# A change to a kernel

A Trainium2 kernel in raw Bass. Each change is traced through the code before it is run; then its result is given, and at the end why.

## The inputs

From the reference program:

~~~python
kernel_name = 'mk_decoder_preln_d1_seqx_r4_f9f6ab'
~~~

The reference program's inputs, by name, type and shape:

~~~text
x: float32 [8, 256, 256]
ctx_1024: float32 [8, 256, 256]
L0_attn_Wq: float32 [256, 256]
L0_attn_bq: float32 [256]
L0_attn_Wk: float32 [256, 256]
L0_attn_bk: float32 [256]
L0_attn_Wv: float32 [256, 256]
L0_attn_bv: float32 [256]
L0_attn_Wo: float32 [256, 256]
L0_attn_bo: float32 [256]
L0_xattn_Wq: float32 [256, 256]
L0_xattn_Wk: float32 [256, 256]
L0_xattn_Wv: float32 [256, 256]
L0_xattn_Wfc: float32 [256, 256]
L0_ffn_gamma: float32 [256]
L0_ffn_beta: float32 [256]
L0_ffn_Wg: float32 [8, 256]
L0_ffn_W1: float32 [8, 256, 1024]
L0_ffn_b1: float32 [8, 1024]
L0_ffn_W2: float32 [8, 1024, 256]
L0_ffn_b2: float32 [8, 256]
~~~

## The kernel

This version passes the check below. Parts that the changes do not touch are left out, as marked.

~~~python
import concourse.bass as bass
from concourse import mybir
from contextlib import ExitStack
NTOK = 2048
D = 256
F = 1024
E = 8
NI = 16
G = 256
NT = 23
NA = 2 * NT
NROW = NTOK + 128
CONSTS = {}
_at = 0
for _name, _n in (("ident", 128), ("lower", 128), ("ones", 128), ("block", 128), ("head", 8),
                  ("iotas", 128), ("iotaa", NA), ("tri", 64), ("thr", 8), ("tok1", 16),
                  ("iotae", 8), ("iotag", NT), ("m01", 2), ("spare", 1)):
    CONSTS[_name] = (_at, _at + _n)
    _at += _n
NCONST = _at
class Queue:
    def __init__(self, sem):
        self.sem = sem
        self.count = 0
        self.items = []
    def __call__(self, fn, *waits):
        self.count += 1
        self.items.append((fn, waits, (self.sem, 1)))
        return (self.sem, self.count)
    def dma(self, fn, slot, *waits):
        slot[1] += 16
        self.items.append((fn, waits, (slot[0], 16)))
        return (slot[0], slot[1])
    def wait(self, *waits):
        self.items.append((None, waits, None))
    def run(self, eng):
        met = []
        for fn, waits, inc in self.items:
            for sem, value in waits:
                if not any(s is sem and v >= value for s, v in met):
                    eng.wait_ge(sem, value)
                    met = [(s, v) for s, v in met if s is not sem] + [(sem, value)]
            if fn is not None:
                fn(eng).then_inc(*inc)
class Bank:
    def __init__(self, ap):
        self.ap = ap
        self.read = ()
def decoder_layer(nc, x, ctx_in, ctxT, aw, ab, awo, abo, xw, xwqT, xfc, ff, b1, b2, gb, wg, consts, out):
# ... lines 50 to 54 left out
    ALU = mybir.AluOpType
    ACT = mybir.ActivationFunctionType
    X = mybir.AxisListType.X
    P = 128
    with ExitStack() as top:
        phase = ExitStack()
        top.enter_context(phase)
        def sem(name):
            return top.enter_context(nc.semaphore(name))
        def sb(name, shape, dt=fp32, where=top):
            return where.enter_context(nc.sbuf_tensor(name, shape, dt))
        pe, act, dve, pool, sp = (Queue(sem(n)) for n in ("s_pe", "s_act", "s_dve", "s_pool", "s_sp"))
        def slot(name):
            return [sem(name), 0]
        banks = [Bank(top.enter_context(nc.psum_tensor(f"bank{i}", [P, 512], fp32))) for i in range(8)]
        logits = banks[7]
        turn = [0]
        def bank():
            b = banks[turn[0] % 7]
            turn[0] += 1
            return b
        xn_d = nc.dram_tensor("xn_rows", [NTOK, D], fp32, kind="Internal").ap()
        cs = sb("cs", [P, NCONST])
        eps = sb("eps", [P, 4])
# ... lines 79 to 86 left out
        def const(name):
            a, b = CONSTS[name]
            return cs[:, a:b]
        ident = const("ident")
        def pa(name, shape, dt=fp32):
            return sb(name, shape, dt, phase)
        xin = pa("xin", [P, NI, D])
        cin = [pa(f"cin{k}", [P, 2, D]) for k in range(3)]
        cT = [pa(f"cT{k}", [P, 2, 256]) for k in range(3)]
# ... lines 96 to 113 left out
        xT_l = [pa(f"xT_l{k}", [P, 2, 256], f32r) for k in range(2)]
        tq = pa("tq", [P, 512])
        tk = pa("tk", [P, 2, D])
        phq = [pa(f"phq{k}", [P, 2, 256]) for k in range(2)]
        phk = [pa(f"phk{k}", [P, 2, D]) for k in range(2)]
        va = [pa(f"va{k}", [P, 2, 2, 132]) for k in range(2)]
        kvb = [pa(f"kvb{k}", [P, 2, 136]) for k in range(2)]
        rn = pa("rn", [P, 2, 16])
# ... lines 122 to 128 left out
        x2T_l = [pa(f"x2T_l{k}", [P, 2, 256], f32r) for k in range(2)]
        cT_h = [pa(f"cT_h{k}", [P, 2, 256], f32r) for k in range(2)]
        cT_l = [pa(f"cT_l{k}", [P, 2, 256], f32r) for k in range(2)]
        junk = pa("junk", [P, D])
        vsb = [pa(f"vsb{k}", [P, 2, D]) for k in range(2)]
# ... lines 134 to 144 left out
        mv = [[pa(f"mv{k}{n}", [P, 2, 2]) for k in range(2)] for n in range(3)]
        rs = [[pa(f"rs{k}{n}", [P, 8]) for k in range(2)] for n in range(5)]
        T = {}
        dc = [slot(f"d_c{k}") for k in range(3)]
        dct = [slot(f"d_ct{k}") for k in range(3)]
        def load_ctx(b):
            k = b % 3
            T["c", b] = sp.dma(lambda e: e.dma_start(cin[k][:, :, :],
                                                     ctx_in[b * 256:(b + 1) * 256, :].rearrange("(i p) d -> p i d", p=P)),
                               dc[k], *T.get(("cin_free", k), ()))
            T["ct", b] = sp.dma(lambda e: e.dma_start(cT[k][:, :, :],
                                                      ctxT[:, b * 256:(b + 1) * 256].rearrange("(j p) n -> p j n", p=P)),
                                dct[k], *T.get(("cTb_free", k), ()))
        def load_w(q, dst, src, name):
            return q.dma(lambda e: e.dma_start(dst[:, :, :], src.rearrange("(j p) n -> p j n", p=P)), slot(name))
        t_x = []
        for q in range(4):
            def load_x(e, q=q):
                return e.dma_start(xin[:, 4 * q:4 * q + 4, :],
                                   x[q * 512:(q + 1) * 512, :].rearrange("(i p) d -> p i d", p=P))
            t_x.append(sp.dma(load_x, slot(f"d_x{q}")))
            if q == 0:
                t_cs = sp.dma(lambda e: e.dma_start(cs[:, :], consts), slot("d_cs"))
                t_aw = load_w(act, aw_f, aw, "d_aw")
                t_ab = act.dma(lambda e: e.dma_start(ab_f[:, :], ab.partition_broadcast(2)), slot("d_ab"))
                load_ctx(0)
                t_xw = load_w(act, xw_f, xw, "d_xw")
                t_fc = load_w(sp, xfc_f, xfc, "d_fc")
                t_xq = load_w(sp, xqT_f, xwqT, "d_xq")
                t_wo = load_w(sp, awo_f, awo, "d_wo")
                load_ctx(1)
            if q == 1:
                t_gb = sp.dma(lambda e: e.dma_start(xnT_sb[:, :, :], gb), slot("d_gb"))
                t_wg = load_w(sp, wg_f, wg, "d_wg")
                load_ctx(2)
        t_z = pool(lambda e: e.memset(zero[:, :], 0.0))
        t_ep = pool(lambda e: e.memset(eps[:, 0:1], -0.5))
        t_on = pool(lambda e: e.memset(one_f[:, :], 1.0))
        t_va = [pool(lambda e, k=k: e.memset(va[k][:, :, :, 128:129], 1.0)) for k in range(2)]
        pool(lambda e: e.memset(eps[:, 1:2], -1.0))
        t_m1 = pool(lambda e: e.memset(eps[:, 2:3], 1.0))
        t_sp = act.dma(lambda e: e.dma_start(out[NTOK:NROW, :], zero[:, :]), slot("d_sp"), t_z)
        one = dve(lambda e: e.tensor_copy(one_r[:, :], one_f[:, :]), t_on)
        def split(q_h, q_l, h, l, src, *w):
            th = q_h(lambda e: e.tensor_copy(h, src), *w)
            tl = q_l(lambda e: e.tensor_tensor(l, src, h.bitcast(fp32), ALU.subtract), th)
            return th, tl
        def norm1(b):
            k = b % 2
            for i in range(2):
                dve(lambda e, i=i: e.bn_stats(st[0][k][:, i, :], xin[:, 2 * b + i, :]), t_x[b // 2])
            for i in range(2):
                t = dve(lambda e, i=i: e.bn_aggr(mv[0][k][:, i, :], st[0][k][:, i, :]), (dve.sem, dve.count - 1))
            t = pool(lambda e: e.tensor_scalar(rs[0][k][:, 0:2], mv[0][k][:, :, 1], 1e-5, None, ALU.add), t)
            t = pool(lambda e: e.tensor_tensor(rs[0][k][:, 2:4], rs[0][k][:, 0:2],
                                               eps[:, 0:1].to_broadcast([P, 2]), ALU.pow), t, t_ep)
            for i in range(2):
                t2 = dve(lambda e, i=i: e.tensor_scalar(xln[k][:, i, :], xin[:, 2 * b + i, :], mv[0][k][:, i, 0:1],
                                                        rs[0][k][:, 2 + i:3 + i], ALU.subtract, ALU.mult),
                         t, *T.get(("xln_free", k), ()))
            T["xln", b] = t2
        norm1(0)
        t_awh, t_awl = split(dve, dve, aw_h[:, :, :], aw_l[:, :, :], aw_f[:, :, :], t_aw)
        t = dve(lambda e: e.tensor_scalar(ab_f[:, 0:512], ab_f[:, 0:512], 1.0, None, ALU.add), t_ab)
        t = dve(lambda e: e.tensor_copy(ab_h[:, :], ab_f[:, :]), t)
        t = dve(lambda e: e.tensor_tensor(ab_f[:, :], ab_f[:, :], ab_h[:, :].bitcast(fp32), ALU.subtract), t)
        t_b = dve(lambda e: e.tensor_scalar(ab_t[:, :], ab_h[:, :].bitcast(fp32), const("m01")[0:2, 0:1], None, ALU.mult), t, t_cs)
        t_bias = dve(lambda e: e.scalar_tensor_tensor(ab_r[:, :], ab_f[:, :], const("m01")[0:2, 1:2], ab_t[:, :],
                                                      ALU.mult, ALU.add), t_b)
        def transposes(src, dst, ready, b):
            def go(e):
                for j in range(2):
                    for i in range(2):
                        last = e.transpose(dst.ap[:, j * 256 + i * 128:j * 256 + i * 128 + 128],
                                           src[:, i, j * 128:(j + 1) * 128], ident)
                return last
            return pe(go, ready, t_cs, *dst.read)
        def ctx_split(b):
            k = b % 2
            th, tl = split(pool, pool, cT_h[k][:, :, :], cT_l[k][:, :, :], cT[b % 3][:, :, :], T["ct", b],
                           *T.get(("cT_free", k), ()))
            T["cTb_free", b % 3] = (tl,)
            T["cT", b] = (th, tl)
        ctx_split(0)
        t_xkh, t_xkl = split(dve, dve, xk_h[:, :, :], xk_l[:, :, :], xw_f[:, :, D:3 * D], t_xw)
        T["qm"] = []
        for k in range(2):
            T["qm"] += split(pool, pool, qm_h[k][:, :, 0:D], qm_l[k][:, :, 0:D], xw_f[:, :, 0:D], t_xw)
        def three(e, o, ah, al, bh, bl, terms, first, last):
            n = 3 * terms
            m = 0
            for t in range(terms):
                for a_, b_ in ((ah, bh), (ah, bl), (al, bh)):
                    r = e.matmul(o, a_(t), b_(t), start=first and m == 0, stop=last and m == n - 1)
                    m += 1
            return r
        def s0(b):
            k = b % 2
            bk = bank()
            t = transposes(xln[k], bk, T["xln", b], b)
            T["xln_free", k] = (t,)
            def post():
                th = act(lambda e: e.activation(xT_h[k][:, :, :], bk.ap[:, :], ACT.Copy), t, *T.get(("xT_free", k), ()))
                tl = dve(lambda e: e.tensor_tensor(xT_l[k][:, :, :], bk.ap[:, :].rearrange("p (j n) -> p j n", j=2),
                                                   xT_h[k][:, :, :].bitcast(fp32), ALU.subtract), th)
                bk.read = (th, tl)
                T["xT", b] = (th, tl)
            return post
        def s1(b):
            k = b % 2
            bq = bank()
            bkv = [bank(), bank()]
            def goq(e):
                for m in range(2):
                    o = bq.ap[:, m * 256:(m + 1) * 256]
                    c = slice(m * 128, (m + 1) * 128)
                    e.matmul(o, ab_r[:, c], one_r[:, :], start=True, stop=False)
                    last = three(e, o, lambda t: aw_h[:, t, c], lambda t: aw_l[:, t, c],
                                 lambda t: xT_h[k][:, t, :], lambda t: xT_l[k][:, t, :], 2, False, True)
                return last
            tq_ = pe(goq, t_awl, t_bias, one, *T["xT", b], *bq.read)
            tkv = []
            for i in range(2):
                def gokv(e, i=i):
                    o = bkv[i].ap[:, :]
                    c = slice(i * 128, (i + 1) * 128)
                    e.matmul(o, one_r[:, 0:128], ab_r[:, 256:768], start=True, stop=False)
                    return three(e, o, lambda t: xT_h[k][:, t, c], lambda t: xT_l[k][:, t, c],
                                 lambda t: aw_h[:, t, 256:768], lambda t: aw_l[:, t, 256:768], 2, False, True)
                tkv.append(pe(gokv, *bkv[i].read))
            T["xT_free", k] = (tkv[1],)
            def post():
                tm = dve(lambda e: e.tensor_scalar(tq[:, :], bq.ap[:, :], 1.0, None, ALU.min), tq_, *T.get("tq_free", ()))
                ta = act(lambda e: e.activation(tq[:, :], tq[:, :], ACT.Exp, bias=eps[:, 1:2]), tm, t_m1)
                td = dve(lambda e: e.tensor_tensor(phq[k][:, :, :].rearrange("p a n -> p (a n)"), tq[:, :], bq.ap[:, :], ALU.max),
                         ta, *T.get(("phq_free", k), ()))
                bq.read = (ta, td)
                T["tq_free"] = (td,)
                T["phq", b] = td
                tks = []
                for i in range(2):
                    ta = act(lambda e, i=i: e.activation(tk[:, i, :], bkv[i].ap[:, 0:D], ACT.Relu, bias=eps[:, 2:3], scale=-1.0),
                             tkv[i], *T.get("tk_free", ()))
                    ta = act(lambda e, i=i: e.activation(tk[:, i, :], tk[:, i, :], ACT.Exp, scale=-1.0), ta)
                    tv = act(lambda e, i=i: e.activation(va[k][:, i, :, 0:128],
                                                         bkv[i].ap[:, D:2 * D].rearrange("p (m n) -> p m n", m=2), ACT.Copy),
                             *T.get(("va_free", k), ()))
                    td = dve(lambda e, i=i: e.tensor_tensor(phk[k][:, i, :], tk[:, i, :], bkv[i].ap[:, 0:D], ALU.max), tv, *T.get(("phk_free", k), ()))
                    bkv[i].read = (tv, td)
                    tks += [tv, td]
                T["tk_free"] = (td,)
                T["phk", b] = tks
            return post
        def s2(b):
            k = b % 2
            bk = bank()
            def go(e):
                for m in range(2):
                    for i in range(2):
                        last = e.matmul(bk.ap[:, m * 132:m * 132 + 129], phk[k][:, i, m * 128:(m + 1) * 128],
                                        va[k][:, i, m, 0:129], start=i == 0, stop=i == 1)
                return last
            t = pe(go, *T["phk", b], *t_va, *bk.read)
            T["phk_free", k] = T["va_free", k] = (t,)
            def post():
                fr = T.get(("kvb_free", k), ())
                ts = []
                for m in range(2):
                    ts.append(dve(lambda e, m=m: e.tensor_tensor(kvb[k][:, m, 0:128], bk.ap[:, m * 132:m * 132 + 128],
                                                                 const("block"), ALU.mult), t, t_cs, *fr))
                    ts.append(dve(lambda e, m=m: e.tensor_scalar(kvb[k][:, m, 128:136], const("head"),
                                                                 bk.ap[:, m * 132 + 128:m * 132 + 129], None, ALU.mult)))
                bk.read = (ts[-1],)
                T["kvb", b] = ts[-1]
            return post
        def s3(b):
            k = b % 2
            bn = [bank(), bank()]
            tn = []
            for i in range(2):
                def go(e, i=i):
                    for m in range(2):
                        last = e.matmul(bn[i].ap[:, m * 136:(m + 1) * 136], phq[k][:, m, i * 128:(i + 1) * 128],
                                        kvb[k][:, m, :], start=True, stop=True)
                    return last
                tn.append(pe(go, T["phq", b], T["kvb", b], *bn[i].read))
            T["phq_free", k] = T["kvb_free", k] = (tn[1],)
            def post():
                for i in range(2):
                    v = bn[i].ap[:, 0:272].rearrange("p (m n) -> p m n", m=2)
                    t = dve(lambda e, i=i, v=v: e.tensor_scalar(rn[:, i, :].rearrange("p (m h) -> p m h", m=2), v[:, :, 128:136],
                                                           1e-6, None, ALU.add), tn[i])
                    t = dve(lambda e, i=i: e.reciprocal(rn2[:, i, :], rn[:, i, :]), t)
                    for m in range(2):
                        t2 = dve(lambda e, i=i, m=m, v=v: e.tensor_tensor(
                            at_s[k][:, i, m * 128:(m + 1) * 128].rearrange("p (h c) -> p h c", h=8),
                            v[:, m, 0:128].rearrange("p (h c) -> p h c", h=8),
                            rn2[:, i, m * 8:(m + 1) * 8].unsqueeze(2).to_broadcast([P, 8, 16]), ALU.mult),
                            t, *T.get(("at_free", k), ()))
                    bn[i].read = (t2,)
                T["at", b] = t2
            return post
        def s4(b):
            k = b % 2
            bk = bank()
            t = transposes(at_s[k], bk, T["at", b], b)
            T["at_free", k] = (t,)
            def post():
                ta = act(lambda e: e.activation(aT[k][:, :, :], bk.ap[:, :], ACT.Copy), t, *T.get(("aT_free", k), ()))
                bk.read = (ta,)
                T["aT", b] = ta
            return post
        def s5(b):
            k = b % 2
            bk = bank()
            def go(e):
                for i in range(2):
                    o = bk.ap[:, i * 256:(i + 1) * 256]
                    e.matmul(o, one_r[:, 0:128], ab_r[:, 768:1024], start=True, stop=False)
                    for j in range(2):
                        last = e.matmul(o, aT[k][:, j, i * 128:(i + 1) * 128], awo_f[:, j, :], start=False, stop=j == 1)
                return last
            t = pe(go, T["aT", b], t_wo, *bk.read)
            T["aT_free", k] = (t,)
            def post():
                td = dve(lambda e: e.tensor_tensor(x1[k][:, :, :], xin[:, 2 * b:2 * b + 2, :],
                                                   bk.ap[:, :].rearrange("p (i n) -> p i n", i=2), ALU.add),
                         t, *T.get(("x1_free", k), ()))
                bk.read = (td,)
                for i in range(2):
                    dve(lambda e, i=i: e.bn_stats(st[1][k][:, i, :], x1[k][:, i, :]), td)
                for i in range(2):
                    ts = dve(lambda e, i=i: e.bn_aggr(mv[1][k][:, i, :], st[1][k][:, i, :]), (dve.sem, dve.count - 1))
                ts = pool(lambda e: e.tensor_scalar(rs[1][k][:, 0:2], mv[1][k][:, :, 1], 1e-5, None, ALU.add), ts)
                ts = pool(lambda e: e.tensor_tensor(rs[1][k][:, 2:4], rs[1][k][:, 0:2],
                                                    eps[:, 0:1].to_broadcast([P, 2]), ALU.pow), ts)
                for i in range(2):
                    t2 = dve(lambda e, i=i: e.tensor_scalar(x2l[k][:, i, :], x1[k][:, i, :], mv[1][k][:, i, 0:1],
                                                            rs[1][k][:, 2 + i:3 + i], ALU.subtract, ALU.mult),
                             ts, *T.get(("x2l_free", k), ()))
                T["x2l", b] = t2
                tp = pool(lambda e: e.tensor_tensor(xc[k][:, :, :], x1[k][:, :, :], cin[b % 3][:, :, :], ALU.add),
                          td, T["c", b], *T.get(("xc_free", k), ()))
                T["xc", b] = tp
                T["cin_free", b % 3] = (tp,)
                T["x1_free", k] = (t2, tp)
            return post
        def s6(b):
            k = b % 2
            bk = bank()
            t = transposes(x2l[k], bk, T["x2l", b], b)
            T["x2l_free", k] = (t,)
            def post():
                th = act(lambda e: e.activation(x2T_h[k][:, :, :], bk.ap[:, :], ACT.Copy), t, *T.get(("x2T_free", k), ()))
                tl = dve(lambda e: e.tensor_tensor(x2T_l[k][:, :, :], bk.ap[:, :].rearrange("p (j n) -> p j n", j=2),
                                                   x2T_h[k][:, :, :].bitcast(fp32), ALU.subtract), th)
                bk.read = (th, tl)
                T["x2T", b] = (th, tl)
            return post
        def c1(b):
            k = b % 2
            bs = [bank(), bank()]
            tc = []
            for i in range(2):
                def go(e, i=i):
                    c = slice(i * 128, (i + 1) * 128)
                    return three(e, bs[i].ap[:, :], lambda t: cT_h[k][:, t, c], lambda t: cT_l[k][:, t, c],
                                 lambda t: xk_h[:, t, :], lambda t: xk_l[:, t, :], 2, True, True)
                tc.append(pe(go, *T["cT", b], t_xkl, *bs[i].read))
            T["cT_free", k] = (tc[1],)
            def post():
                r = rs[2][k]
                tv = []
                for i in range(2):
                    ta = act(lambda e, i=i: e.activation(junk[:, :], bs[i].ap[:, 0:D], ACT.Square, accum_out=r[:, i:i + 1]),
                             tc[i], *T.get("junk", ()))
                    T["junk"] = (ta,)
                    tv.append(act(lambda e, i=i: e.activation(vsb[k][:, i, :], bs[i].ap[:, D:2 * D], ACT.Copy),
                                  *T.get(("vsb_free", k), ())))
                t = pool(lambda e: e.tensor_scalar(r[:, 2:4], r[:, 0:2], 1e-24, None, ALU.max), tv[1])
                t = pool(lambda e: e.tensor_tensor(r[:, 4:6], r[:, 2:4], eps[:, 0:1].to_broadcast([P, 2]), ALU.pow), t)
                for i in range(2):
                    td = dve(lambda e, i=i: e.scalar_tensor_tensor(wkv[k][:, i, :], bs[i].ap[:, 0:D], r[:, 4 + i:5 + i],
                                                                   vsb[k][:, i, :], ALU.mult, ALU.mult),
                             t, tv[i], *T.get(("wkv_free", k), ()))
                    bs[i].read = (tv[i], td)
                T["vsb_free", k] = (td,)
                T["wkv", b] = td
            return post
        def c2(b):
            k = b % 2
            bk = bank()
            def go(e):
                for m in range(2):
                    for i in range(2):
                        last = e.matmul(bk.ap[:, m:m + 1], wkv[k][:, i, m * 128:(m + 1) * 128],
                                        const("ones")[:, 0:1], start=i == 0, stop=i == 1)
                return last
            t = pe(go, T["wkv", b], *bk.read)
            T["wkv_free", k] = (t,)
            def post():
                td = dve(lambda e: e.tensor_copy(kvc[:, k, :], bk.ap[:, 0:2]), t)
                bk.read = (td,)
                for m in range(2):
                    t2 = dve(lambda e, m=m: e.tensor_scalar(fcs[k][:, m, :], xfc_f[:, m, :], kvc[:, k, m:m + 1], None, ALU.mult),
                             td, t_fc, *T.get(("fcs_free", k), ()))
                T["fcs", b] = t2
            return post
        def c3(b):
            k = b % 2
            bk = bank()
            def go(e):
                for m in range(2):
                    for j in range(2):
                        last = e.matmul(bk.ap[:, m * 256:(m + 1) * 256], xqT_f[:, j, m * 128:(m + 1) * 128],
                                        fcs[k][:, j, :], start=j == 0, stop=j == 1)
                return last
            t = pe(go, T["fcs", b], t_xq, *bk.read)
            T["fcs_free", k] = (t,)
            def post():
                v = bk.ap[:, :].rearrange("p (j n) -> p j n", j=2)
                th = act(lambda e: e.activation(qm_h[k][:, :, D:2 * D], v, ACT.Copy), t, *T.get(("qm_free", k), ()))
                tl = dve(lambda e: e.tensor_tensor(qm_l[k][:, :, D:2 * D], v, qm_h[k][:, :, D:2 * D].bitcast(fp32),
                                                   ALU.subtract), th)
                bk.read = (th, tl)
                T["m", b] = (th, tl)
            return post
        dbase = [slot("d_b0"), slot("d_b1")]
        dxn = [slot("d_n0"), slot("d_n1")]
        def s7(b):
            k = b % 2
            bs = [bank(), bank()]
            tc = []
            for i in range(2):
                def go(e, i=i):
                    c = slice(i * 128, (i + 1) * 128)
                    return three(e, bs[i].ap[:, :], lambda t: x2T_h[k][:, t, c], lambda t: x2T_l[k][:, t, c],
                                 lambda t: qm_h[k][:, t, :], lambda t: qm_l[k][:, t, :], 2, True, True)
                tc.append(pe(go, *T["x2T", b], *T["m", b], *T["qm"], *bs[i].read))
            T["x2T_free", k] = T["qm_free", k] = (tc[1],)
            def post():
                r = rs[3][k]
                for i in range(2):
                    ta = act(lambda e, i=i: e.activation(junk[:, :], bs[i].ap[:, 0:D], ACT.Square, accum_out=r[:, i:i + 1]),
                             tc[i], *T.get("junk", ()))
                    T["junk"] = (ta,)
                t = pool(lambda e: e.tensor_scalar(r[:, 2:4], r[:, 0:2], 1e-24, None, ALU.max), ta)
                t = pool(lambda e: e.tensor_tensor(r[:, 4:6], r[:, 2:4], eps[:, 0:1].to_broadcast([P, 2]), ALU.pow), t)
                for i in range(2):
                    td = dve(lambda e, i=i: e.scalar_tensor_tensor(x2[k][:, i, :], bs[i].ap[:, D:2 * D], r[:, 4 + i:5 + i],
                                                                   xc[k][:, i, :], ALU.mult, ALU.add),
                             t, T["xc", b], *T.get(("x2_free", k), ()))
                    bs[i].read = (td,)
                T["xc_free", k] = (td,)
                for i in range(2):
                    dve(lambda e, i=i: e.bn_stats(st[2][k][:, i, :], x2[k][:, i, :]), (dve.sem, dve.count - 1))
                for i in range(2):
                    ts = dve(lambda e, i=i: e.bn_aggr(mv[2][k][:, i, :], st[2][k][:, i, :]), (dve.sem, dve.count - 1))
                r = rs[4][k]
                var = mv[2][k][:, :, 1]
                ts = pool(lambda e: e.tensor_scalar(r[:, 0:2], var, 1e-5, None, ALU.add), ts)
                ts = pool(lambda e: e.tensor_tensor(r[:, 2:4], r[:, 0:2], eps[:, 0:1].to_broadcast([P, 2]), ALU.pow), ts)
                tr = pool(lambda e: e.tensor_tensor(r[:, 4:6], r[:, 2:4], r[:, 2:4], ALU.mult), ts)
                ts = pool(lambda e: e.tensor_tensor(r[:, 4:6], r[:, 4:6], var, ALU.mult), tr)
                ts = pool(lambda e: e.tensor_scalar(r[:, 4:6], r[:, 4:6], 1e-5, None, ALU.add), ts)
                ts = pool(lambda e: e.tensor_tensor(r[:, 6:8], r[:, 4:6], eps[:, 0:1].to_broadcast([P, 2]), ALU.pow), ts)
                for i in range(2):
                    ty = dve(lambda e, i=i: e.tensor_scalar(y3[k][:, i, :], x2[k][:, i, :], mv[2][k][:, i, 0:1],
                                                            rs[4][k][:, 2 + i:3 + i], ALU.subtract, ALU.mult),
                             tr, *T.get(("y3_free", k), ()))
                for i in range(2):
                    tn = dve(lambda e, i=i: e.tensor_scalar(xn0[k][:, i, :], y3[k][:, i, :],
                                                            rs[4][k][:, 6 + i:7 + i], None, ALU.mult),
                             ts, ty, *T.get(("xn0_free", k), ()))
                T["xn0", b] = tn
                tb = pool(lambda e: e.tensor_tensor(base[k][:, :, :], x2[k][:, :, :], y3[k][:, :, :], ALU.add),
                          ty, *T.get(("base_free", k), ()))
                T["x2_free", k] = (tb, ty)
                T["y3_free", k] = (tb, tn)
                rows = slice(b * 256, (b + 1) * 256)
                T["outb", b] = sp.dma(lambda e: e.dma_start(out[rows, :].rearrange("(i p) d -> p i d", p=P), base[k][:, :, :]),
                                      dbase[k], tb)
                T["base_free", k] = (T["outb", b],)
                T["xnd", b] = sp.dma(lambda e: e.dma_start(xn_d[rows, :].rearrange("(i p) d -> p i d", p=P), xn0[k][:, :, :]),
                                     dxn[k], tn)
            return post
        def s8(b):
            k = b % 2
            bk = bank()
            t = transposes(xn0[k], bk, T["xn0", b], b)
            T["xn0_free", k] = (t, T["xnd", b])
            def post():
                for j in range(2):
                    ta = act(lambda e, j=j: e.activation(xnT[k][:, j, :], bk.ap[:, j * 256:(j + 1) * 256], ACT.Identity,
                                                         bias=beta(j), scale=gamma(j)),
                             t, t_gb, *T.get(("xnT_free", k), ()))
                bk.read = (ta,)
                T["xnT", b] = ta
            return post
        def s9(b):
            k = b % 2
            def go(e):
                for i in range(2):
                    for j in range(2):
                        c = (2 * b + i) * 8
                        last = e.matmul(logits.ap[:, c:c + 8], xnT[k][:, j, i * 128:(i + 1) * 128], wg_f[:, j, :],
                                        start=j == 0, stop=j == 1)
                return last
            T["lg", b] = pe(go, T["xnT", b], t_wg)
            T["xnT_free", k] = (T["lg", b],)
            return None
        waiting = []
        def flush(n=0):
            while len(waiting) > n:
                waiting.pop(0)()
        def do(stage, b):
            if 0 <= b < 8:
                post = stage(b)
                if post is not None:
                    waiting.append(post)
                flush(1)
            else:
                flush(0)
        for s in range(9):
            if 0 < s < 8:
                ctx_split(s)
            do(s0, s)
            do(s5, s - 1)
            do(s1, s)
            do(s6, s - 1)
            if 3 <= s + 2 < 8:
                load_ctx(s + 2)
            do(c1, s)
            do(s2, s)
            do(s7, s - 1)
            do(c2, s)
            do(s3, s)
            do(c3, s)
            do(s8, s - 1)
            if s < 7:
                norm1(s + 1)
            do(s4, s)
            flush(0)
            do(s9, s - 1)
        flush()
        ended = ((pe.sem, pe.count), (act.sem, act.count), (dve.sem, dve.count), (pool.sem, pool.count),
                 T["xnd", 6], T["xnd", 7], T["outb", 6], T["outb", 7], t_sp)
        phase.close()
        pool.wait(*ended)
        dve.wait(*ended)
        L = sb("L", [P, NI, E])
# ... lines 596 to 599 left out
        M = [sb(f"M{n}", [P, NI, E]) for n in range(2)]
# ... lines 601 to 629 left out
        def v(fn, *w):
            return dve(fn, (dve.sem, dve.count), *w)
        def bc(ap, n):
            return ap.unsqueeze(2).to_broadcast([P, ap.shape[1], n])
        def rep(ap, n):
            return ap.unsqueeze(1).to_broadcast([P, n, ap.shape[1]])
# ... lines 636 to 639 left out
        tl = v(lambda e: e.tensor_copy(L[:, :, :], logits.ap[:, 0:128].rearrange("p (i c) -> p i c", c=E)), T["lg", 7])
# ... lines 641 to 643 left out
        def onehot(src, top_, dst):
            v(lambda e: e.tensor_tensor(w1[:, :, :], src[:, :, :], bc(top_, E), ALU.is_equal))
            v(lambda e: e.scalar_tensor_tensor(w1[:, :, :], w1[:, :, :], -8.0, rep(const("iotae"), NI), ALU.mult, ALU.add))
            v(lambda e: e.tensor_reduce(id1[:, :], w1[:, :, :], X, ALU.min))
            v(lambda e: e.tensor_scalar(id1[:, :], id1[:, :], 8.0, None, ALU.add))
            return v(lambda e: e.tensor_tensor(dst[:, :, :], rep(const("iotae"), NI), bc(id1[:, :], E), ALU.is_equal))
# ... lines 650 to 657 left out
        def gorank(e):
            o = br.ap[:, 0:136].rearrange("p (i c) -> p i c", c=E)
            e.matmul(o, lowb[:, 0:128], Mb[:, :, :], start=True, stop=False)
            for i in range(NI):
                last = e.matmul(o[:, i + 1:NI + 1, :], lowb[:, 128:256],
                                Mb[:, i, :].unsqueeze(1).to_broadcast([P, NI - i, E]), start=False, stop=i == NI - 1)
            return last
# ... lines 665 to 686 left out
        br.read = (tpos,)
# ... lines 688 to 702 left out
        def goinv(e):
            for n in range(32):
                last = e.matmul(bi.ap[:, 0:3 * NA], ohB[:, n, :], mvv[:, n, :, :].rearrange("p a n -> p (a n)"),
                                start=n == 0, stop=n == 31)
            return last
        tinv = pe(goinv, toh, *bi.read)
        v(lambda e: e.tensor_copy(vt[:, :, :], bi.ap[:, 0:3 * NA].rearrange("p (a n) -> p a n", a=3)), tinv)
        bi.read = ((dve.sem, dve.count),)
# ... lines 711 to 737 left out
        U = {}
        regs = {}
        def load_w1(g):
            k = g % 2
            def go(e):
                regs[g] = e.value_load(tei[0:1, g:g + 1], min_val=0, max_val=E - 1)
                return e.dma_start(w1r[k][:, :], ff[bass.ds(regs[g], 1), :, 0:2048].rearrange("a p n -> (a p) n"))
            U["w1r", g] = sp.dma(go, dw1[k], t_te, *(ended if g < 2 else ()), *U.get(("w1r_free", k), ()))
            U["bs", g] = sp.dma(lambda e: e.dma_start(bs_[g % 3][:, :],
                                                      ff[bass.ds(regs[g], 1), :, 4096:4104 + D].rearrange("a p n -> (a p) n")),
                                dbs[g % 3], *U.get(("bs_free", g % 3), ()))
        def load_w2(g):
            k = g % 2
            U["w2r", g] = sp.dma(lambda e: e.dma_start(w2r[k][:, :],
                                                       ff[bass.ds(regs[g], 1), :, 2048:4096].rearrange("a p n -> (a p) n")),
                                 dw2[k], *U.get(("w2r_free", k), ()))
        def gather(g):
            k = g % 3
            U["xg", g] = []
            for i in range(2):
                U["xg", g].append(pool.dma(lambda e, i=i: e.indirect_dma_start(
                    out=xg[k][:, i, :], out_offset=None, in_=xn_d[:, :],
                    in_offset=bass.IndirectOffsetOnAxis(ap=idxg[:, 2 * g + i:2 * g + i + 1], axis=0)),
                    dg[2 * k + i], t_ig, *(ended if g < 3 else ()), *U.get(("xg_free", k), ())))
        def split_w(which, g, part):
            raw, h, l = (w1r, w1h, w1l) if which == "w1" else (w2r, w2h, w2l)
            k = g % 2
            c = slice(part * 1024, part * 1024 + 1024)
            th = act(lambda e: e.activation(h[k][:, c], raw[k][:, c], ACT.Copy), U[which + "r", g], *U.get((which + "_free", k), ()))
            tl = dve(lambda e: e.tensor_tensor(l[k][:, c], raw[k][:, c], h[k][:, c].bitcast(fp32), ALU.subtract), th)
            U[which, g, part] = (th, tl)
            U[which + "r_free", k] = (tl,)
# ... lines 770 to 772 left out
            def go(e):
                for j in range(2):
                    for i in range(2):
                        last = e.transpose(bk.ap[:, j * 256 + i * 128:j * 256 + i * 128 + 128],
                                           xg[g % 3][:, i, j * 128:(j + 1) * 128], ident)
                return last
# ... lines 779 to 792 left out
            def go(e):
                for m in range(2):
                    c = slice((2 * q + m) * 128, (2 * q + m + 1) * 128)
                    last = three(e, bk.ap[:, m * 256:(m + 1) * 256], lambda t: w(w1h)[:, t, c], lambda t: w(w1l)[:, t, c],
                                 lambda t: xh[k][:, t, :], lambda t: xl[k][:, t, :], 2, True, True)
                return last
# ... lines 799 to 818 left out
            def go(e):
                c = slice(i * 128, (i + 1) * 128)
                return three(e, bk.ap[:, 0:D], lambda t: hh[k][:, t, c], lambda t: hl[k][:, t, c],
                             lambda t: w(w2h)[:, t, :], lambda t: w(w2l)[:, t, :], 8, True, True)
# ... lines 823 to 877 left out
    def put(name, v):
        a, b = CONSTS[name]
        c[:, a:b] = v
# ... lines 881 to 895 left out
def kernel(**inputs):
# ... lines 897 to 929 left out
    args = [nc.dram_tensor(k, v.shape, mb.dt.from_np(v.dtype), kind="ExternalInput").ap() for k, v in arrays.items()]
    args.append(nc.dram_tensor("y_", (NROW, D), mb.dt.float32, kind="ExternalOutput").ap())
# ... lines 932 to 935 left out
~~~

## The check

Each version is built for the chip and then run in the instruction-level simulator with its race detector on. The run must end, and the outputs must be finite and agree with the reference within bounds. A version can fail by a data race, a semaphore race, a deadlock, NaN or inf, wrong values, a read of memory that it has not written, or a refusal by the build. The simulator fills memory that was never written with NaN and refuses most reads of bytes that still belong to an earlier tile.

## Change 1, to the kernel above

~~~diff
--- before.py
+++ after.py
@@ -152,6 +152,8 @@
             T["c", b] = sp.dma(lambda e: e.dma_start(cin[k][:, :, :],
                                                      ctx_in[b * 256:(b + 1) * 256, :].rearrange("(i p) d -> p i d", p=P)),
                                dc[k], *T.get(("cin_free", k), ()))
+        def load_ctxT(b):
+            k = b % 3
             T["ct", b] = sp.dma(lambda e: e.dma_start(cT[k][:, :, :],
                                                       ctxT[:, b * 256:(b + 1) * 256].rearrange("(j p) n -> p j n", p=P)),
                                 dct[k], *T.get(("cTb_free", k), ()))
@@ -167,15 +169,18 @@
                 t_cs = sp.dma(lambda e: e.dma_start(cs[:, :], consts), slot("d_cs"))
                 t_aw = load_w(act, aw_f, aw, "d_aw")
                 t_ab = act.dma(lambda e: e.dma_start(ab_f[:, :], ab.partition_broadcast(2)), slot("d_ab"))
+                load_ctxT(0)
                 load_ctx(0)
                 t_xw = load_w(act, xw_f, xw, "d_xw")
                 t_fc = load_w(sp, xfc_f, xfc, "d_fc")
                 t_xq = load_w(sp, xqT_f, xwqT, "d_xq")
                 t_wo = load_w(sp, awo_f, awo, "d_wo")
+                load_ctxT(1)
                 load_ctx(1)
             if q == 1:
                 t_gb = sp.dma(lambda e: e.dma_start(xnT_sb[:, :, :], gb), slot("d_gb"))
                 t_wg = load_w(sp, wg_f, wg, "d_wg")
+                load_ctxT(2)
                 load_ctx(2)
         t_z = pool(lambda e: e.memset(zero[:, :], 0.0))
         t_ep = pool(lambda e: e.memset(eps[:, 0:1], -0.5))
@@ -198,12 +203,17 @@
             t = pool(lambda e: e.tensor_scalar(rs[0][k][:, 0:2], mv[0][k][:, :, 1], 1e-5, None, ALU.add), t)
             t = pool(lambda e: e.tensor_tensor(rs[0][k][:, 2:4], rs[0][k][:, 0:2],
                                                eps[:, 0:1].to_broadcast([P, 2]), ALU.pow), t, t_ep)
+            T["rs0", b] = t
+        def norm1b(b):
+            k = b % 2
+            t = T["rs0", b]
             for i in range(2):
                 t2 = dve(lambda e, i=i: e.tensor_scalar(xln[k][:, i, :], xin[:, 2 * b + i, :], mv[0][k][:, i, 0:1],
                                                         rs[0][k][:, 2 + i:3 + i], ALU.subtract, ALU.mult),
                          t, *T.get(("xln_free", k), ()))
             T["xln", b] = t2
         norm1(0)
+        norm1b(0)
         t_awh, t_awl = split(dve, dve, aw_h[:, :, :], aw_l[:, :, :], aw_f[:, :, :], t_aw)
         t = dve(lambda e: e.tensor_scalar(ab_f[:, 0:512], ab_f[:, 0:512], 1.0, None, ALU.add), t_ab)
         t = dve(lambda e: e.tensor_copy(ab_h[:, :], ab_f[:, :]), t)
@@ -221,7 +231,7 @@
             return pe(go, ready, t_cs, *dst.read)
         def ctx_split(b):
             k = b % 2
-            th, tl = split(pool, pool, cT_h[k][:, :, :], cT_l[k][:, :, :], cT[b % 3][:, :, :], T["ct", b],
+            th, tl = split(dve, pool, cT_h[k][:, :, :], cT_l[k][:, :, :], cT[b % 3][:, :, :], T["ct", b],
                            *T.get(("cT_free", k), ()))
             T["cTb_free", b % 3] = (tl,)
             T["cT", b] = (th, tl)
@@ -249,11 +259,10 @@
                                                    xT_h[k][:, :, :].bitcast(fp32), ALU.subtract), th)
                 bk.read = (th, tl)
                 T["xT", b] = (th, tl)
-            return post
-        def s1(b):
+            return [post]
+        def s1q(b):
             k = b % 2
             bq = bank()
-            bkv = [bank(), bank()]
             def goq(e):
                 for m in range(2):
                     o = bq.ap[:, m * 256:(m + 1) * 256]
@@ -263,6 +272,19 @@
                                  lambda t: xT_h[k][:, t, :], lambda t: xT_l[k][:, t, :], 2, False, True)
                 return last
             tq_ = pe(goq, t_awl, t_bias, one, *T["xT", b], *bq.read)
+            def part1():
+                tm = dve(lambda e: e.tensor_scalar(tq[:, :], bq.ap[:, :], 1.0, None, ALU.min), tq_, *T.get("tq_free", ()))
+                T["tq"] = act(lambda e: e.activation(tq[:, :], tq[:, :], ACT.Exp, bias=eps[:, 1:2]), tm, t_m1)
+            def part2():
+                td = dve(lambda e: e.tensor_tensor(phq[k][:, :, :].rearrange("p a n -> p (a n)"), tq[:, :], bq.ap[:, :], ALU.max),
+                         T["tq"], *T.get(("phq_free", k), ()))
+                bq.read = (td,)
+                T["tq_free"] = (td,)
+                T["phq", b] = td
+            return [part1, part2]
+        def s1k(b):
+            k = b % 2
+            bkv = [bank(), bank()]
             tkv = []
             for i in range(2):
                 def gokv(e, i=i):
@@ -273,28 +295,25 @@
                                  lambda t: aw_h[:, t, 256:768], lambda t: aw_l[:, t, 256:768], 2, False, True)
                 tkv.append(pe(gokv, *bkv[i].read))
             T["xT_free", k] = (tkv[1],)
-            def post():
-                tm = dve(lambda e: e.tensor_scalar(tq[:, :], bq.ap[:, :], 1.0, None, ALU.min), tq_, *T.get("tq_free", ()))
-                ta = act(lambda e: e.activation(tq[:, :], tq[:, :], ACT.Exp, bias=eps[:, 1:2]), tm, t_m1)
-                td = dve(lambda e: e.tensor_tensor(phq[k][:, :, :].rearrange("p a n -> p (a n)"), tq[:, :], bq.ap[:, :], ALU.max),
-                         ta, *T.get(("phq_free", k), ()))
-                bq.read = (ta, td)
-                T["tq_free"] = (td,)
-                T["phq", b] = td
-                tks = []
+            tv = []
+            def part1():
                 for i in range(2):
                     ta = act(lambda e, i=i: e.activation(tk[:, i, :], bkv[i].ap[:, 0:D], ACT.Relu, bias=eps[:, 2:3], scale=-1.0),
                              tkv[i], *T.get("tk_free", ()))
-                    ta = act(lambda e, i=i: e.activation(tk[:, i, :], tk[:, i, :], ACT.Exp, scale=-1.0), ta)
-                    tv = act(lambda e, i=i: e.activation(va[k][:, i, :, 0:128],
-                                                         bkv[i].ap[:, D:2 * D].rearrange("p (m n) -> p m n", m=2), ACT.Copy),
-                             *T.get(("va_free", k), ()))
-                    td = dve(lambda e, i=i: e.tensor_tensor(phk[k][:, i, :], tk[:, i, :], bkv[i].ap[:, 0:D], ALU.max), tv, *T.get(("phk_free", k), ()))
-                    bkv[i].read = (tv, td)
-                    tks += [tv, td]
+                    act(lambda e, i=i: e.activation(tk[:, i, :], tk[:, i, :], ACT.Exp, scale=-1.0), ta)
+                    tv.append(act(lambda e, i=i: e.activation(va[k][:, i, :, 0:128],
+                                                              bkv[i].ap[:, D:2 * D].rearrange("p (m n) -> p m n", m=2), ACT.Copy),
+                                  *T.get(("va_free", k), ())))
+            def part2():
+                tks = []
+                for i in range(2):
+                    td = dve(lambda e, i=i: e.tensor_tensor(phk[k][:, i, :], tk[:, i, :], bkv[i].ap[:, 0:D], ALU.max),
+                             tv[i], *T.get(("phk_free", k), ()))
+                    bkv[i].read = (td,)
+                    tks += [tv[i], td]
                 T["tk_free"] = (td,)
                 T["phk", b] = tks
-            return post
+            return [part1, part2]
         def s2(b):
             k = b % 2
             bk = bank()
@@ -316,7 +335,7 @@
                                                                  bk.ap[:, m * 132 + 128:m * 132 + 129], None, ALU.mult)))
                 bk.read = (ts[-1],)
                 T["kvb", b] = ts[-1]
-            return post
+            return [post]
         def s3(b):
             k = b % 2
             bn = [bank(), bank()]
@@ -343,7 +362,7 @@
                             t, *T.get(("at_free", k), ()))
                     bn[i].read = (t2,)
                 T["at", b] = t2
-            return post
+            return [post]
         def s4(b):
             k = b % 2
             bk = bank()
@@ -353,7 +372,7 @@
                 ta = act(lambda e: e.activation(aT[k][:, :, :], bk.ap[:, :], ACT.Copy), t, *T.get(("aT_free", k), ()))
                 bk.read = (ta,)
                 T["aT", b] = ta
-            return post
+            return [post]
         def s5(b):
             k = b % 2
             bk = bank()
@@ -378,17 +397,19 @@
                 ts = pool(lambda e: e.tensor_scalar(rs[1][k][:, 0:2], mv[1][k][:, :, 1], 1e-5, None, ALU.add), ts)
                 ts = pool(lambda e: e.tensor_tensor(rs[1][k][:, 2:4], rs[1][k][:, 0:2],
                                                     eps[:, 0:1].to_broadcast([P, 2]), ALU.pow), ts)
+                T["rs1", b] = ts
+            def part2():
                 for i in range(2):
                     t2 = dve(lambda e, i=i: e.tensor_scalar(x2l[k][:, i, :], x1[k][:, i, :], mv[1][k][:, i, 0:1],
                                                             rs[1][k][:, 2 + i:3 + i], ALU.subtract, ALU.mult),
-                             ts, *T.get(("x2l_free", k), ()))
+                             T["rs1", b], *T.get(("x2l_free", k), ()))
                 T["x2l", b] = t2
                 tp = pool(lambda e: e.tensor_tensor(xc[k][:, :, :], x1[k][:, :, :], cin[b % 3][:, :, :], ALU.add),
-                          td, T["c", b], *T.get(("xc_free", k), ()))
+                          t2, T["c", b], *T.get(("xc_free", k), ()))
                 T["xc", b] = tp
                 T["cin_free", b % 3] = (tp,)
                 T["x1_free", k] = (t2, tp)
-            return post
+            return [post, part2]
         def s6(b):
             k = b % 2
             bk = bank()
@@ -400,7 +421,7 @@
                                                    x2T_h[k][:, :, :].bitcast(fp32), ALU.subtract), th)
                 bk.read = (th, tl)
                 T["x2T", b] = (th, tl)
-            return post
+            return [post]
         def c1(b):
             k = b % 2
             bs = [bank(), bank()]
@@ -423,6 +444,10 @@
                                   *T.get(("vsb_free", k), ())))
                 t = pool(lambda e: e.tensor_scalar(r[:, 2:4], r[:, 0:2], 1e-24, None, ALU.max), tv[1])
                 t = pool(lambda e: e.tensor_tensor(r[:, 4:6], r[:, 2:4], eps[:, 0:1].to_broadcast([P, 2]), ALU.pow), t)
+                T["rs2", b] = (t, *tv)
+            def part2():
+                r = rs[2][k]
+                t, *tv = T["rs2", b]
                 for i in range(2):
                     td = dve(lambda e, i=i: e.scalar_tensor_tensor(wkv[k][:, i, :], bs[i].ap[:, 0:D], r[:, 4 + i:5 + i],
                                                                    vsb[k][:, i, :], ALU.mult, ALU.mult),
@@ -430,7 +455,7 @@
                     bs[i].read = (tv[i], td)
                 T["vsb_free", k] = (td,)
                 T["wkv", b] = td
-            return post
+            return [post, part2]
         def c2(b):
             k = b % 2
             bk = bank()
@@ -449,7 +474,7 @@
                     t2 = dve(lambda e, m=m: e.tensor_scalar(fcs[k][:, m, :], xfc_f[:, m, :], kvc[:, k, m:m + 1], None, ALU.mult),
                              td, t_fc, *T.get(("fcs_free", k), ()))
                 T["fcs", b] = t2
-            return post
+            return [post]
         def c3(b):
             k = b % 2
             bk = bank()
@@ -468,7 +493,7 @@
                                                    ALU.subtract), th)
                 bk.read = (th, tl)
                 T["m", b] = (th, tl)
-            return post
+            return [post]
         dbase = [slot("d_b0"), slot("d_b1")]
         dxn = [slot("d_n0"), slot("d_n1")]
         def s7(b):
@@ -490,6 +515,10 @@
                     T["junk"] = (ta,)
                 t = pool(lambda e: e.tensor_scalar(r[:, 2:4], r[:, 0:2], 1e-24, None, ALU.max), ta)
                 t = pool(lambda e: e.tensor_tensor(r[:, 4:6], r[:, 2:4], eps[:, 0:1].to_broadcast([P, 2]), ALU.pow), t)
+                T["rs3", b] = t
+            def part2():
+                r = rs[3][k]
+                t = T["rs3", b]
                 for i in range(2):
                     td = dve(lambda e, i=i: e.scalar_tensor_tensor(x2[k][:, i, :], bs[i].ap[:, D:2 * D], r[:, 4 + i:5 + i],
                                                                    xc[k][:, i, :], ALU.mult, ALU.add),
@@ -508,6 +537,9 @@
                 ts = pool(lambda e: e.tensor_tensor(r[:, 4:6], r[:, 4:6], var, ALU.mult), tr)
                 ts = pool(lambda e: e.tensor_scalar(r[:, 4:6], r[:, 4:6], 1e-5, None, ALU.add), ts)
                 ts = pool(lambda e: e.tensor_tensor(r[:, 6:8], r[:, 4:6], eps[:, 0:1].to_broadcast([P, 2]), ALU.pow), ts)
+                T["rs4", b] = (tr, ts)
+            def part3():
+                tr, ts = T["rs4", b]
                 for i in range(2):
                     ty = dve(lambda e, i=i: e.tensor_scalar(y3[k][:, i, :], x2[k][:, i, :], mv[2][k][:, i, 0:1],
                                                             rs[4][k][:, 2 + i:3 + i], ALU.subtract, ALU.mult),
@@ -527,7 +559,7 @@
                 T["base_free", k] = (T["outb", b],)
                 T["xnd", b] = sp.dma(lambda e: e.dma_start(xn_d[rows, :].rearrange("(i p) d -> p i d", p=P), xn0[k][:, :, :]),
                                      dxn[k], tn)
-            return post
+            return [post, part2, part3]
         def s8(b):
             k = b % 2
             bk = bank()
@@ -540,7 +572,7 @@
                              t, t_gb, *T.get(("xnT_free", k), ()))
                 bk.read = (ta,)
                 T["xnT", b] = ta
-            return post
+            return [post]
         def s9(b):
             k = b % 2
             def go(e):
@@ -552,41 +584,40 @@
                 return last
             T["lg", b] = pe(go, T["xnT", b], t_wg)
             T["xnT_free", k] = (T["lg", b],)
-            return None
-        waiting = []
-        def flush(n=0):
-            while len(waiting) > n:
-                waiting.pop(0)()
+            return []
+        after = []
         def do(stage, b):
-            if 0 <= b < 8:
-                post = stage(b)
-                if post is not None:
-                    waiting.append(post)
-                flush(1)
-            else:
-                flush(0)
-        for s in range(9):
-            if 0 < s < 8:
-                ctx_split(s)
+            new = stage(b) if 0 <= b < 8 else []
+            for parts in after:
+                parts.pop(0)()
+            after[:] = [parts for parts in after if parts]
+            if new:
+                after.append(new)
+        for s in range(-1, 10):
+            if 3 <= s + 3 < 8:
+                load_ctxT(s + 3)
+            if 3 <= s + 1 < 8:
+                load_ctx(s + 1)
             do(s0, s)
             do(s5, s - 1)
-            do(s1, s)
+            do(s1q, s)
+            if 0 < s + 1 < 8:
+                ctx_split(s + 1)
+            do(s8, s - 2)
+            do(s1k, s)
             do(s6, s - 1)
-            if 3 <= s + 2 < 8:
-                load_ctx(s + 2)
-            do(c1, s)
+            do(c1, s + 1)
+            if 0 < s + 1 < 8:
+                norm1(s + 1)
+            do(s9, s - 2)
             do(s2, s)
             do(s7, s - 1)
-            do(c2, s)
+            if 0 < s + 1 < 8:
+                norm1b(s + 1)
+            do(c2, s + 1)
             do(s3, s)
-            do(c3, s)
-            do(s8, s - 1)
-            if s < 7:
-                norm1(s + 1)
+            do(c3, s + 1)
             do(s4, s)
-            flush(0)
-            do(s9, s - 1)
-        flush()
         ended = ((pe.sem, pe.count), (act.sem, act.count), (dve.sem, dve.count), (pool.sem, pool.count),
                  T["xnd", 6], T["xnd", 7], T["outb", 6], T["outb", 7], t_sp)
         phase.close()
~~~

### Trace

1. The diff, in order.
- `load_ctx` is cut in two: `load_ctxT` fills `cT[k]` (slot `dct`), `load_ctx` fills `cin[k]` (slot `dc`). Preamble calls cover blocks 0 to 2.
- `norm1` stores `T["rs0", b]`; `norm1b` writes `xln`.
- `ctx_split` puts the copy into `cT_h` on `dve` and keeps the subtract on `pool`.
- Stages return lists of parts.
- `s1` becomes `s1q` (one bank, `tq`, `phq`) and `s1k` (two banks, `tk`, `va`, `phk`); `bq.read` and `bkv[i].read` shrink to `(td,)`.
- `s5` gets `part2` (`x2l`, `xc`), whose `tp` waits on `t2`.
- `c1` gets `part2` (`wkv`).
- `s7` gets `part2` (`x2`, statistics, `rs[4]`) and `part3` (`y3`, `xn0`, `base`, DMAs).
- `do` and the main loop are rewritten, with s from -1 to 9.

2. Scheduling rule. `do` calls the stage, pops one part from each list in `after`, then appends the new list. Part 1 is therefore traced in the next `do`, part 2 in the one after. Out-of-range blocks still pop. Are all keys present when read?
- s=-1: `c1(0)` uses `ctx_split(0)`. Its parts run at `do(s9)` and `do(s2)`, before `c2(0)` reads `T["wkv", 0]`. The `c2` post runs at `do(s3)`, before `c3(0)`.
- s=0: the `s0` post runs at `do(s5)`, before `s1q(0)` reads `T["xT", 0]`. The `s1k` parts run at `do(s6)` and `do(c1)`, before `s2(0)`. The `s2` post runs at `do(s7)`, before `s3(0)`.
- s=4: the post of `s4(3)` runs at `do(s0, 4)`, before `s5(3)`. The `s5` parts run at `do(s1q)` and `do(s8)`, before `s6(3)`. The `s6` post runs at `do(c1)`, before `s7(3)`, whose `T["m", 3]` came at s=2.
- s=9: `s8(7)` uses `xn0` from `s7(7)` part 3, traced at `do(c3)` with s=8. Its post runs at `do(s1k)`, before `s9(7)`. Nothing remains in `after`. Every wait names an item already counted, so no cycle can form.

3. Can a bank be taken again before its `read` is set? An iteration takes 17 banks from seven. `s7` takes p and p+1, `c2` p+2, `s3` p+3 and p+4; `s7` part 2 sets the reads while `do(s3)` runs. `c3` takes p+5 and `s4` p+6, so p returns at the next `s0`. `s1k` sets its reads after `c1` took p+3 and p+4, and `c1` sets its own after `s2` took p+2. All come before the seventh next allocation.

4. Do the shorter reads lose a reader? For `bkv[i]`, `td` waits on `tv[i]`, which follows Relu on the strict FIFO `act` queue. For `bq`, ACT touches only `tq`, and both DVE reads end by `td`. The accesses of ACT and DVE to one bank remain ordered by `tv[i]`.

5. Context buffers. `load_ctxT(3)` at s=0 waits on `cTb_free` of slot 0, set by `ctx_split(0)`; `load_ctxT(4)` at s=1 uses the one from `ctx_split(1)`. `load_ctx(3)` at s=2 waits on `cin_free` from `s5(0)` part 2, traced at s=1. The last are `load_ctxT(7)` at s=4 and `load_ctx(7)` at s=6. In `ctx_split`, pool's `tl` waits on `th`, and `th` carries the waits on `T["ct", b]` and `cT_free`. The DVE copy has SBUF operands, which is legal.

6. Norm 1. `norm1b(s + 1)` waits on the pool result, which followed `bn_aggr`; DVE had met `t_x` at `bn_stats`. `xln_free` comes from `s0(s - 1)`. The `norm1b(0)` call precedes `s0(0)`.

7. Queued functions run late: `Queue.__call__` only appends `fn`, and `fn(eng)` is called in `run`. Does every lambda still see the name it saw when traced? `k`, `bk`, `bkv` and `bs` are each bound once per call. In `c1`, `post` and `part2` each bind `r = rs[2][k]` once, so both agree. `s7` needs more care, since a second binding `r = rs[4][k]` follows.

8. `s7` before the change: one function `post` held both bindings. All its lambdas captured the same cell, so at `run` every `r` was `rs[4][k]`: the `accum_out`, the `max`, the `pow` and the scale of `x2` all met in one buffer. The first binding to `rs[3][k]` never took effect in them, yet the code was consistent.

9. `s7` after the change: `post` has its own `r = rs[3][k]`, bound once. The ACT sums go to `rs[3][k][:, 0:2]` and pool's `pow` to `rs[3][k][:, 4:6]`. `part2` starts with `r = rs[3][k]` and queues `scalar_tensor_tensor(x2[k][:, i, :], bs[i].ap[:, D:2 * D], r[:, 4 + i:5 + i], ...)`, whose default binds only `i`. Later in the same `part2` stands `r = rs[4][k]`; `part3` starts only after it. At `run` the lambda therefore reads `rs[4][k][:, 4 + i:5 + i]`.

10. Who writes those bytes before block 0? With k=0, the only writers of `rs[4][0][:, 4:6]` are the pool instructions in `part2`: `tensor_tensor(r[:, 4:6], r[:, 2:4], r[:, 2:4], ALU.mult)` and its successors. They wait, through `bn_aggr` and `bn_stats`, on this very `x2` being produced. The block 0 read thus always precedes the first write. Each tensor is a separate `pa(f"rs{k}{n}", ...)`, so no write under `rs[3]` can supply it.

11. Is the read a race instead? The writes follow the read through the DVE semaphore. For block 2, the read of `rs[4][0]` follows block 0's pool writes: `xn0` waited on `ts` on the same DVE queue. The order is fixed, so the contents are wrong without a race. Block 1 meets the same with `rs[4][1]`; from block 2 on, the value would be stale.

12. Consequence. The scale column is never-written SBUF, filled with NaN. The product goes into `x2`, then into `bn_stats`, `base` and the output rows of blocks 0 and 1.

13. Remaining places. `s5` part 2: `tp` waits on `t2`, later than `td` on DVE, so `x1` is complete. `s7` part 3 names `rs[4][k]` outright and waits on `tr` and `ts`. `ended` is formed after the loop and covers all counts. The omitted lines hold declarations and the later phase; none can rebind the local `r` of `part2`.

14. Weighing. Schedule, banks and semaphores close. The one fault is certain on every schedule: block 0's `x2` takes its scale from `rs[4][0][:, 4:6]` before anything has written it. The forecast is a read of never-written memory, with NaN in the result as its visible sign.

Verdict before the run: it reads memory that it has not written, or goes out of bounds (chance of passing: 3 in 100).

### Result

The version read memory that it had not written, or went out of bounds.

~~~text
RuntimeError: Attempt to read data for sbuf tensor rs04 (id: 115) accessed memory that's uninitialized
~~~

## Trying a fix

Step 9 found this fault: `rs04` is `rs[4][0]`, the buffer that the late-run lambda in `s7`'s `part2` reads for `x2`. A repair can keep `rs[3][k]` in that lambda; binding `r=r` when it is queued does so without merging the two buffers.

~~~diff
--- before.py
+++ after.py
@@ -521,5 +521,5 @@
                 t = T["rs3", b]
                 for i in range(2):
-                    td = dve(lambda e, i=i: e.scalar_tensor_tensor(x2[k][:, i, :], bs[i].ap[:, D:2 * D], r[:, 4 + i:5 + i],
+                    td = dve(lambda e, i=i, r=r: e.scalar_tensor_tensor(x2[k][:, i, :], bs[i].ap[:, D:2 * D], r[:, 4 + i:5 + i],
                                                                    xc[k][:, i, :], ALU.mult, ALU.add),
                              t, T["xc", b], *T.get(("x2_free", k), ()))
~~~

The default is evaluated while `r` still names `rs[3][k]`, where pool has put the inverse root, and the instruction already waits on that pool result. The other lambdas of `part2` keep `rs[4][k]`. Reuse of `rs[3][k]` two blocks later is ordered behind this DVE read through `x2l` and PE. No space or semaphore count changes. The remaining risk is a fault in the new schedule that the early stop hid. Chance of passing: 90 in 100.

The patched version passed the check.

The run confirms that binding `r=r` in the `x2` lambda lets the whole check pass; the patched version was not run on a chip. The patch cures the fault: the scale now comes from `rs[3][k]`, where `post` puts it. It adds no wait and gives up no overlap or part of the change. The printed lines show no other place where a split function reads a rebound local.

## Why change 1 failed

The rule comes from the code: `Queue.__call__` only stores `fn` and `run` calls it later, so a stored lambda sees the last value of each captured local unless a default binds it when it is queued. Before the change both bindings of `r` stood in one `post`, so writers and readers shared `rs[4][k]`; that protected these lines.

A chip would be harmed too (not run): blocks 0 and 1 would scale by leftover SBUF bytes, and later blocks by what the block two before left in those columns, a variance ratio instead of the norm's scale.

The trace in hindsight. The forecast was right, and by the real cause. Steps 7 to 10 decided it, and they hold. Recounted, 17 banks per iteration, the part order for s from -1 to 9 and the context slots all hold.

Steps 12 and 14 are off about the sign: they carry NaN through to the output rows and name NaN in the result as what would be seen, while the simulator refused the read itself with a RuntimeError. The failing run settles only which fault is met first. That the schedule, banks and semaphores close is supported by the patched version, which keeps them unchanged and passed. Step 13 touches left-out lines, but the verdict does not rest on them. No second fault was named, and none showed.

To carry over. When a function that queues lambdas for later calling is cut into several, list every captured local that is assigned more than once and check, per new function, which value its lambdas see at run time and whether writers and readers still share one buffer.
